# A change to a kernel

A Trainium2 kernel in Tile. Each change is traced through the code before it is run; then its result is given, and at the end why.

## The inputs

From the reference program:

~~~python
kernel_name = 'mk_decoder_preln_d2_seqx_r4_3b2358'
~~~

The reference program's inputs, by name, type and shape:

~~~text
x: float32 [16, 112, 512]
ctx_2048: float32 [16, 375, 512]
mask_BxSx4224_bf0: bool [16, 112, 1056]
L0_attn_weight_qkv: float32 [768, 512]
L0_attn_weight_proj: float32 [512, 512]
L0_xattn_ln_w: float32 [512]
L0_xattn_ln_b: float32 [512]
L0_xattn_wq: float32 [2048, 512]
L0_xattn_wq_scale: float32 []
L0_xattn_q_in_scale: float32 [512]
L0_xattn_wqx: float32 [2048, 512]
L0_xattn_wqx_scale: float32 []
L0_xattn_qx_in_scale: float32 [512]
L0_xattn_wk: float32 [1024, 512]
L0_xattn_wk_scale: float32 []
L0_xattn_k_in_scale: float32 [512]
L0_xattn_wv: float32 [1024, 512]
L0_xattn_wv_scale: float32 []
L0_xattn_v_in_scale: float32 [512]
L0_xattn_w_kv_x: float32 [2048, 512]
L0_xattn_qln_w: float32 [128]
L0_xattn_qln_b: float32 [128]
L0_xattn_kln_w: float32 [128]
L0_xattn_kln_b: float32 [128]
L0_xattn_qxln_w: float32 [128]
L0_xattn_qxln_b: float32 [128]
L0_xattn_kxln_w: float32 [128]
L0_xattn_kxln_b: float32 [128]
L0_xattn_wproj: float32 [512, 4096]
L0_xattn_proj_w_scale: float32 []
L0_xattn_proj_in_scale: float32 []
L0_xattn_proj_smooth: float32 [4096]
L0_ffn_gate_w: float32 [512, 8]
L0_ffn_w1: float32 [8, 512, 448]
L0_ffn_w2: float32 [8, 448, 512]
L0_ffn_w3: float32 [8, 512, 448]
L0_ffn_sw1: float32 [512, 448]
L0_ffn_sw2: float32 [448, 512]
L0_ffn_sw3: float32 [512, 448]
L0_ffn_expert_bias: float32 [8]
L1_attn_Wq: float32 [512, 512]
L1_attn_bq: float32 [512]
L1_attn_Wk: float32 [512, 512]
L1_attn_bk: float32 [512]
L1_attn_Wv: float32 [512, 512]
L1_attn_bv: float32 [512]
L1_attn_Wo: float32 [512, 512]
L1_attn_bo: float32 [512]
L1_xattn_wq: float32 [512, 512]
L1_xattn_wk: float32 [512, 512]
L1_xattn_wv: float32 [512, 512]
L1_xattn_wo: float32 [512, 512]
L1_ffn_W_up: float32 [2048, 512]
L1_ffn_W_gate: float32 [2048, 512]
L1_ffn_W_down: float32 [512, 2048]
~~~

## The kernel

This version passes the check below. Parts that the changes do not touch are left out, as marked.

~~~python
import math
from contextlib import ExitStack
import concourse.bass as bass
import concourse.tile as tile
from concourse import mybir
from concourse._compat import with_exitstack
from concourse.masks import make_identity
F32 = mybir.dt.float32
BF16 = mybir.dt.bfloat16
U16 = mybir.dt.uint16
AF = mybir.ActivationFunctionType
ALU = mybir.AluOpType
AX = mybir.AxisListType
PSUM = bass.MemoryType.PSUM
DRAM = bass.MemoryType.DRAM
P = 128
B, S, D = 16, 112, 512
SC = 375
CC = 125
NCH = 3
KC = D // P
GB = 4
NB = B // GB
NT = GB * S
E, HID = 8, 448
HC = 112
FQ = 4
SLOTS, SLOT = 4, 6144
NEG = -1.0e30
EPS = 1e-5
ROUND = 1.5 * 2.0**23
FP8_MAX = 448.0
V_LNW, V_LNB, V_INS, V_QLN, V_KLN, V_QXLN, V_KXLN, V_SMOOTH, V_BQ, V_BK, V_END = (
    0, 4, 8, 24, 26, 28, 30, 32, 64, 68, 72,
)
S_WQ, S_WK, S_WV, S_WQX, S_PIN, S_PW, S_END = 0, 1, 2, 3, 4, 5, 6
def bc(ap, shape):
    return ap.to_broadcast(shape)
class Ctx:
    pass
def chunks(slot, at, c, n, rows=P):
    return slot[:rows, at : at + c * n].rearrange("p (c n) -> p c n", c=c)
def row_stats(k, rows, t):
    nc, n = k.nc, len(rows)
    st = k.small.tile([t, n, 6], F32, tag="bn_st", name="bn_st")
    mv = k.small.tile([t, n, 2], F32, tag="bn_mv", name="bn_mv")
    rs = k.small.tile([t, n], F32, tag="bn_rs", name="bn_rs")
    for i, r in enumerate(rows):
        nc.vector.bn_stats(st[:, i, :], r)
        nc.vector.bn_aggr(mv[:, i, :], st[:, i, :])
    nc.scalar.activation(rs, mv[:, :, 1], AF.Sqrt, bias=k.eps[:t])
    nc.vector.reciprocal(rs, rs)
    return mv, rs
def normalize(k, dst, src, mv, rs, i):
    k.nc.vector.tensor_scalar(
        dst, src, mv[:, i, 0:1], rs[:, i : i + 1], ALU.subtract, ALU.mult
    )
def transposed(k, src, t):
    ps = k.psum.tile([P, KC, t], F32, tag="tr", name="ps_xt", bufs=2)
    for c in range(KC):
        k.nc.tensor.transpose(ps[:, c, :], src[:, c * P : (c + 1) * P], k.ident[:t, :t])
    return ps
def block_xt(k, wk, rows, t):
    nc = k.nc
    xt = wk.tile([P, KC, len(rows) * t], F32, tag="xt", name="xt", bufs=2)
    mv, rs = row_stats(k, rows, t)
    for i, r in enumerate(rows):
        xn = wk.tile([t, D], F32, tag="xn", name="xn", bufs=2)
        normalize(k, xn, r, mv, rs, i)
        nc.scalar.copy(xt[:, :, i * t : (i + 1) * t], transposed(k, xn, t))
    return xt
def softmax_rows(k, wk, ps, t, n, kk, scale, mask):
    nc = k.nc
    sc = wk.tile([t, n, kk], F32, tag="sm_s", name="sm_s", bufs=3)
    mx = k.small.tile([t, n], F32, tag="sm_m", name="sm_m")
    sm = k.small.tile([t, n], F32, tag="sm_d", name="sm_d")
# ... lines 77 to 80 left out
        src, scale = sc, 1.0
    else:
        src = ps
    nc.vector.tensor_reduce(mx, src, AX.X, ALU.max)
    nc.vector.tensor_tensor(sc, src, bc(mx.unsqueeze(2), [t, n, kk]), ALU.subtract)
    nc.scalar.activation(sc, sc, AF.Exp, scale=scale)
# ... lines 87 to 90 left out
def narrow_heads(k, wk, xt, t, ng, qw, q_evac, kw, k_evac, v_of, scale, mask):
    nc, n = k.nc, ng * t
    at = wk.tile([P, KC, GB * t], F32, tag="at", name="at", bufs=2)
    for g in range(KC):
        qp = k.psum.tile([P, 512], F32, tag="mm", name="ps_q", bufs=3)
# ... lines 96 to 99 left out
        qt = wk.tile([P, GB * t], F32, tag="qt", name="qt", bufs=2)
        q_evac(qt[:, :n], qp[:, :n], g)
        kp = k.psum.tile([P, 512], F32, tag="mm", name="ps_k", bufs=3)
# ... lines 103 to 113 left out
        for i in range(ng):
            tok = slice(i * t, (i + 1) * t)
            ps = k.psum.tile([t, 4, t], F32, tag="sc", name="ps_s", bufs=2)
            nc.tensor.matmul(ps, qt[:, tok], kd[:, :, tok], start=True, stop=True)
            pr = softmax_rows(k, wk, ps, t, 4, t, scale, mask)
            pt = k.psum.tile([t, 4, t], F32, tag="tr", name="ps_pt", bufs=2)
            for j in range(4):
                nc.tensor.transpose(pt[:, j, :], pr[:, j, :], k.ident[:t, :t])
            ptt = wk.tile([t, 4, t], F32, tag="ptt", name="ptt", bufs=2)
            nc.scalar.copy(ptt, pt)
            av = k.psum.tile([P, t], F32, tag="acc", name="ps_av", bufs=1)
# ... lines 125 to 131 left out
def out_rows(k, at, w, i, t, nk=KC):
    po = k.psum.tile([t, D], F32, tag="mm", name="ps_o", bufs=3)
    for c in range(nk):
        k.nc.tensor.matmul(
            po, at[:, c, i * t : (i + 1) * t], w[:, c, :], start=c == 0, stop=c == nk - 1
        )
    return po
def diagonals(k, pool, n):
    k.diag, k.n_diag = [], 0
    for i in range(2):
        kd = pool.tile([P, 4, n], F32, tag=f"kd{i}", name=f"kd{i}")
        k.nc.gpsimd.memset(kd, 0.0)
        k.diag.append(kd)
def stage_attn0(k):
    nc, slot = k.nc, k.slots["attn0", 0]
# ... lines 147 to 150 left out
    with k.tc.tile_pool(name="s1", bufs=1) as wk:
        mask = wk.tile([P, P], F32, tag="mask", name="mask")
# ... lines 153 to 162 left out
        diagonals(k, wk, GB * P)
        def keep(dst, src, *_):
            nc.scalar.copy(dst, src)
        def keep_k(dst, src, g, j):
            (nc.vector.tensor_copy if j % 2 else nc.scalar.copy)(dst, src)
        total = B * S // P
        rows = [k.x_rows[:, i, :] for i in range(total)]
        for i, row in enumerate(rows):
            nc.scalar.dma_start(out=row, in_=k.a["x_sb"][i * P : (i + 1) * P, :])
        for t0 in range(0, total, GB):
            ng = min(GB, total - t0)
            xt = block_xt(k, wk, rows[t0 : t0 + ng], P)
            vn = wk.tile([P, GB, P], F32, tag="vn", name="vn", bufs=2)
            for i in range(ng):
                pv = k.psum.tile([P, P], F32, tag="mm", name="ps_v", bufs=3)
# ... lines 178 to 198 left out
def load_residual(k):
    rows = k.x_dram.rearrange("(s b) d -> b s d", b=B)
    for b in range(B):
        k.nc.sync.dma_start(out=k.x[:, b, :], in_=rows[b])
def to_fp8(k, y, m, t):
    nc = k.nc
    nc.vector.tensor_scalar(y, y, FP8_MAX, -FP8_MAX, ALU.min, ALU.max)
    nc.vector.tensor_scalar(m.bitcast(U16), y.bitcast(U16), 0x7F80, None, ALU.bitwise_and)
    nc.vector.tensor_scalar(m, m, 2.0**-6, 1.5 * 2.0**20, ALU.max, ALU.mult)
    nc.vector.tensor_tensor(t, y, m, ALU.add)
    nc.vector.tensor_tensor(t, t, m, ALU.subtract)
def head_norm(k, wk, x, t, n):
    nc = k.nc
    mean = k.small.tile([t, n], F32, tag=f"hn_m{n}", name="hn_m")
    var = k.small.tile([t, n], F32, tag=f"hn_v{n}", name="hn_v")
    sq = wk.tile([t, n, P], F32, tag="sq", name="sq", bufs=1)
# ... lines 215 to 221 left out
    nc.gpsimd.tensor_tensor(x, x, bc(var.unsqueeze(2), [t, n, P]), ALU.mult)
def scaled_shift(k, dst, src, at):
    k.nc.scalar.activation(
        dst, src, AF.Identity, bias=k.vec[:, at + 1 : at + 2], scale=k.vec[:, at : at + 1]
    )
def project_heads(k, wk, av, acc, wp, h0, first, last):
    nc = k.nc
    y = wk.tile([P, 4, S], BF16, tag="cat_y", name="cat_y", bufs=2)
    m = wk.tile([P, 4, S], BF16, tag="cat_m", name="cat_m", bufs=2)
    t = wk.tile([P, 4, S], F32, tag="cat_t", name="cat_t", bufs=2)
    nc.vector.tensor_tensor(
        y, av, bc(k.r_smooth[:, h0 : h0 + 4].unsqueeze(2), [P, 4, S]), ALU.mult
    )
    to_fp8(k, y, m, t)
    for h in range(4):
        nc.tensor.matmul(
            acc, t[:, h, :], wp[:, h, :], start=first and h == 0, stop=last and h == 3
        )
def add_scaled(k, b, acc):
    k.nc.vector.scalar_tensor_tensor(
        k.x[:, b, :], acc, k.c_proj[:S], k.x[:, b, :], ALU.mult, ALU.add
    )
def stage_fp8_self(k):
    nc = k.nc
    slots = [k.slots["self", q] for q in range(4)]
    with k.tc.tile_pool(name="s2a", bufs=1) as wk:
        for b in range(B):
            z = k.x[:, b, :]
            for i in range(2):
                mv, rs = row_stats(k, [z], S)
                xn = wk.tile([S, D], F32, tag=f"xn{i}", name=f"xn{i}", bufs=2)
# ... lines 253 to 255 left out
            ln = wk.tile([P, KC, S], F32, tag="ln", name="ln", bufs=2)
# ... lines 257 to 260 left out
            y = wk.tile(sh, BF16, tag="xq_y", name="xq_y")
            m = wk.tile(sh, BF16, tag="xq_m", name="xq_m")
            xq = wk.tile(sh, F32, tag="xq", name="xq", bufs=2)
# ... lines 264 to 268 left out
            acc = k.psum.tile([S, D], F32, tag="acc", name="ps_acc", bufs=1)
            for q in range(4):
# ... lines 271 to 274 left out
                qk = wk.tile([S, 6, P], F32, tag="qk", name="qk", bufs=2)
                v = wk.tile([S, 2, P], F32, tag="v", name="v", bufs=2)
                pq = k.psum.tile([S, 512], F32, tag="mm", name="ps_q", bufs=3)
# ... lines 278 to 283 left out
                pkv = k.psum.tile([S, 4, P], F32, tag="mm", name="ps_kv", bufs=3)
# ... lines 285 to 297 left out
                qt = wk.tile([P, 4, S], F32, tag="qt", name="qt", bufs=2)
                kt = wk.tile([P, 2, S], F32, tag="kt", name="kt", bufs=2)
                for dst, h0, n, at in ((qt, 0, 4, V_QLN), (kt, 4, 2, V_KLN)):
                    ps = k.psum.tile([P, n, S], F32, tag="tr", name="ps_t", bufs=2)
# ... lines 302 to 304 left out
                ps = k.psum.tile([S, 4, S], F32, tag="sc", name="ps_s", bufs=2)
# ... lines 306 to 310 left out
                pt = k.psum.tile([S, 4, S], F32, tag="tr", name="ps_pt", bufs=2)
                for h in range(4):
                    nc.tensor.transpose(pt[:, h, :], pr[:, h, :], k.ident[:S, :S])
                ptt = wk.tile([S, 4, S], F32, tag="ptt", name="ptt", bufs=2)
                nc.scalar.copy(ptt, pt)
                av = k.psum.tile([P, 4, S], F32, tag="mm", name="ps_av", bufs=3)
# ... lines 317 to 325 left out
def exp_rows(k, dst, src, scale, sums):
    nc, t = k.nc, dst.shape[0]
    mx = k.small.tile([t, 1], F32, tag="ex_m", name="ex_m", bufs=4)
    nc.vector.tensor_reduce(mx, src, AX.X, ALU.max)
    nc.vector.tensor_scalar(mx, mx, -scale, None, ALU.mult)
    nc.scalar.activation(dst, src, AF.Exp, bias=mx, scale=scale, accum_out=sums)
def stage_fp8_cross(k):
    nc = k.nc
    slots = [k.slots["cross", q] for q in range(4)]
    scale = 1.0 / math.sqrt(P)
    with k.tc.tile_pool(name="s2b", bufs=1) as wk:
        for b in range(B):
            xq = wk.tile([P, KC, S], F32, tag="xq", name="xq", bufs=2)
            nc.sync.dma_start(out=xq, in_=k.xqx_dram[b])
            ct = wk.tile([P, KC, SC], F32, tag="ct", name="ct", bufs=2)
            nc.sync.dma_start(out=ct, in_=k.a["ctx_t"][b])
            acc = k.psum.tile([S, D], F32, tag="acc", name="ps_acc", bufs=1)
            for q in range(4):
# ... lines 344 to 346 left out
                qn = wk.tile([S, 4, P], F32, tag="qn", name="qn", bufs=2)
                kn = wk.tile([CC, 2 * NCH, P], F32, tag="kn", name="kn", bufs=2)
                vn = wk.tile([CC, NCH, 2, P], F32, tag="vn", name="vn", bufs=2)
                pq = k.psum.tile([S, 512], F32, tag="mm", name="ps_q", bufs=3)
# ... lines 351 to 356 left out
                for ch in range(NCH):
                    pkv = k.psum.tile([CC, 4, P], F32, tag="mm", name="ps_kv", bufs=3)
# ... lines 359 to 367 left out
                qt = wk.tile([P, 4, S], F32, tag="qt", name="qt", bufs=2)
                ps = k.psum.tile([P, 4, S], F32, tag="tr", name="ps_t", bufs=2)
# ... lines 370 to 372 left out
                kt = wk.tile([P, 2, SC], F32, tag="kt", name="kt", bufs=2)
                for g in range(2):
                    ps = k.psum.tile([P, NCH, CC], F32, tag="tr", name="ps_t", bufs=2)
# ... lines 376 to 380 left out
                sums = k.small.tile([S, 4], F32, tag="cx_s", name="cx_s")
                heads = []
                for h in range(4):
                    ps = k.psum.tile([S, SC], F32, tag="sc", name="ps_s", bufs=2)
                    nc.tensor.matmul(ps, qt[:, h, :], kt[:, h // 2, :], start=True, stop=True)
                    pr = wk.tile([S, SC], F32, tag="pr", name="pr", bufs=6)
                    exp_rows(k, pr, ps, scale, sums[:, h : h + 1])
                    heads.append(pr)
                nc.vector.reciprocal(sums, sums)
                for h in range(4):
                    nc.vector.tensor_scalar(
                        heads[h], heads[h], sums[:, h : h + 1], None, ALU.mult
                    )
                ptt = wk.tile([CC, NCH, 4, S], F32, tag="ptt", name="ptt", bufs=1)
                for ch in range(NCH):
                    pt = k.psum.tile([CC, 4, S], F32, tag="tr", name="ps_pt", bufs=2)
                    for h in range(4):
                        nc.tensor.transpose(
                            pt[:, h, :], heads[h][:, ch * CC : (ch + 1) * CC], k.ident[:S, :S]
                        )
                    nc.scalar.copy(ptt[:, ch], pt)
                av = k.psum.tile([P, 4, S], F32, tag="mm", name="ps_av", bufs=3)
                for g in range(2):
                    for ch in range(NCH):
# ... lines 405 to 408 left out
                        )
                project_heads(k, wk, av, acc, wp, 16 + 4 * q, q == 0, q == 3)
                if b == B - 1:
                    load_next(k)
            add_scaled(k, b, acc)
def gates(k, wk, xts, gt):
    nc = k.nc
    gw = wk.tile([P, KC, E], F32, tag="gw", name="gw")
    nc.sync.dma_start(out=gw, in_=k.a["L0_ffn_gate_w"].rearrange("(c p) e -> p c e", p=P))
    bias = wk.tile([S, E], F32, tag="gbias", name="gbias")
    nc.sync.dma_start(out=bias, in_=k.a["gate_bias"].partition_broadcast(S))
    sh = [S, B, E]
    new = lambda n: wk.tile(sh, F32, tag=n, name=n)
    one = lambda n: wk.tile([S, B], F32, tag=n, name=n)
    io, s, bs, eq, c, sel = (new(f"g_{n}") for n in ("io", "s", "bs", "eq", "c", "sel"))
    m, d = one("g_m"), one("g_d")
    nc.gpsimd.iota(
        io, pattern=[[0, B], [1, E]], base=0, channel_multiplier=0,
        allow_small_or_imprecise_dtypes=True,
    )
    ps = k.psum.tile(sh, F32, tag="acc", name="ps_g", bufs=1)
    for b in range(B):
        for c4 in range(KC):
            nc.tensor.matmul(
                ps[:, b, :], xts[:, c4, b * S : (b + 1) * S], gw[:, c4, :],
                start=c4 == 0, stop=c4 == KC - 1,
            )
    wide = lambda v: bc(v.unsqueeze(2), sh)
    nc.vector.tensor_reduce(m, ps, AX.X, ALU.max)
    nc.vector.tensor_tensor(s, ps, wide(m), ALU.subtract)
    nc.scalar.activation(s, s, AF.Exp)
    nc.vector.tensor_reduce(d, s, AX.X, ALU.add)
    nc.vector.reciprocal(d, d)
    nc.vector.tensor_tensor(s, s, wide(d), ALU.mult)
    nc.vector.tensor_tensor(bs, s, bc(bias.unsqueeze(1), sh), ALU.add)
    for i in range(2):
        nc.vector.tensor_reduce(m, bs, AX.X, ALU.max)
        nc.vector.tensor_tensor(eq, bs, wide(m), ALU.is_equal)
        nc.vector.scalar_tensor_tensor(c, eq, -64.0, io, ALU.mult, ALU.add)
        nc.vector.tensor_reduce(d, c, AX.X, ALU.min)
        nc.vector.tensor_tensor(eq, c, wide(d), ALU.is_equal)
        if i == 0:
            nc.vector.tensor_copy(sel, eq)
            nc.vector.scalar_tensor_tensor(bs, eq, NEG, bs, ALU.mult, ALU.add)
        else:
            nc.vector.tensor_tensor(sel, sel, eq, ALU.add)
    nc.vector.tensor_tensor(s, s, sel, ALU.mult)
    for g in range(NB):
        pt = k.psum.tile([E, NT], F32, tag="tr", name="ps_gt", bufs=2)
        for i in range(GB):
            nc.tensor.transpose(
                pt[:, i * S : (i + 1) * S], s[:, g * GB + i, :], k.ident[:S, :S]
            )
        nc.vector.tensor_copy(gt[:, g * NT : (g + 1) * NT], pt)
def stage_moe(k):
    nc = k.nc
    with k.tc.tile_pool(name="s3", bufs=1) as wk:
        xt = wk.tile([P, KC, B * S], F32, tag="xts", name="xts")
        for g in range(NB):
            rows = [k.x[:, g * GB + i, :] for i in range(GB)]
            mv, rs = row_stats(k, rows, S)
            for i in range(GB):
                b = g * GB + i
                xn = wk.tile([S, D], F32, tag="xn", name="xn", bufs=2)
                normalize(k, xn, rows[i], mv, rs, i)
                nc.scalar.copy(xt[:, :, b * S : (b + 1) * S], transposed(k, xn, S))
        pick = wk.tile([E, E, P], F32, tag="pick", name="pick")
        nc.gpsimd.memset(pick, 1.0)
        nc.gpsimd.affine_select(
            out=pick, in_=pick, pattern=[[-1, E], [0, P]], compare_op=ALU.is_equal, fill=0.0,
            base=0, channel_multiplier=1,
        )
        gt = wk.tile([E, B * S], F32, tag="gt", name="gt")
        for e in range(-1, E):
            slot = k.slots["expert", e]
            if e == 0:
                gates(k, wk, xt, gt)
            w1 = chunks(slot, 0, KC, HID)
            w3 = chunks(slot, KC * HID, KC, HID)
            w2 = chunks(slot, 2 * KC * HID, 4, D, HC)
            for g in range(NB):
                tok = slice(g * NT, (g + 1) * NT)
                xs = xt[:, :, tok]
                if e >= 0:
                    pg = k.psum.tile([P, NT], F32, tag="acc", name="ps_pg", bufs=1)
                    nc.tensor.matmul(pg, pick[:, e, :], gt[:, tok], start=True, stop=True)
                    xs = wk.tile([P, KC, NT], F32, tag="xs", name="xs", bufs=2)
                    nc.vector.tensor_tensor(
                        xs, xt[:, :, tok], bc(pg.unsqueeze(1), [P, KC, NT]), ALU.mult
                    )
                h = wk.tile([HC, 4, NT], F32, tag="h", name="h", bufs=2)
                for f in range(4):
                    cols = slice(f * HC, (f + 1) * HC)
                    p1 = k.psum.tile([HC, NT], F32, tag="sc", name="ps_1", bufs=2)
                    p3 = k.psum.tile([HC, NT], F32, tag="tr", name="ps_3", bufs=2)
                    for pp, w in ((p1, w1), (p3, w3)):
                        for c in range(KC):
                            nc.tensor.matmul(
                                pp, w[:, c, cols], xs[:, c, :], start=c == 0, stop=c == 3
                            )
                    sl = wk.tile([HC, NT], F32, tag="xn", name="sl", bufs=2)
                    nc.scalar.activation(sl, p1, AF.Silu)
                    nc.vector.tensor_tensor(h[:, f, :], sl, p3, ALU.mult)
                for i in range(GB):
                    b = g * GB + i
                    po = out_rows(k, h, w2, i, S, 4)
                    nc.vector.tensor_tensor(k.x[:, b, :], k.x[:, b, :], po, ALU.add)
            load_next(k)
def stage_attn1(k):
    nc = k.nc
    wq, wkk = (chunks(k.slots["attn1", 0], 2048 * i, KC, D) for i in range(2))
    wv, wo = (chunks(k.slots["attn1", 1], 2048 * i, KC, D) for i in range(2))
    root = 1.0 / math.sqrt(math.sqrt(32.0))
    with k.tc.tile_pool(name="s4", bufs=1) as wk:
        mask = wk.tile([S, S], F32, tag="mask", name="mask")
        nc.gpsimd.memset(mask, 0.0)
        nc.gpsimd.affine_select(
            out=mask, in_=mask, pattern=[[-1, S]], compare_op=ALU.is_ge, fill=NEG,
            base=0, channel_multiplier=1,
        )
        rows = wk.tile([S, 2, D], F32, tag="rows", name="rows")
        nc.sync.dma_start(out=rows, in_=k.a["attn1_rows"].partition_broadcast(S))
        diagonals(k, wk, NT)
        def q_evac(dst, src, g):
            nc.vector.tensor_scalar(
                dst, src, k.vec[:, V_BQ + g : V_BQ + g + 1], root, ALU.add, ALU.mult
            )
        def k_evac(dst, src, g, j):
            bias = k.vec[32 * j : 32 * j + 32, V_BK + g : V_BK + g + 1]
            nc.vector.tensor_scalar(dst, src, bias, root, ALU.add, ALU.mult)
        for g in range(NB):
            xt = block_xt(k, wk, [k.x[:, g * GB + i, :] for i in range(GB)], S)
            vn = wk.tile([S, GB, D], F32, tag="vn", name="vn")
            for i in range(GB):
                pv = out_rows(k, xt, wv, i, S)
                nc.vector.tensor_tensor(vn[:, i, :], pv, rows[:, 0, :], ALU.add)
            at = narrow_heads(
                k, wk, xt, S, GB,
                lambda c, h: wq[:, c, h * P : (h + 1) * P], q_evac,
                lambda c, h: wkk[:, c, h * P : (h + 1) * P], k_evac,
                lambda i, h, j: vn[:, i, h * P + 32 * j : h * P + 32 * j + 32],
                1.0, mask,
            )
            for i in range(GB):
                b = g * GB + i
                po = out_rows(k, at, wo, i, S)
                ob = wk.tile([S, D], F32, tag="ob", name="ob", bufs=2)
                nc.vector.tensor_tensor(ob, po, rows[:, 1, :], ALU.add)
                nc.gpsimd.tensor_tensor(k.x[:, b, :], k.x[:, b, :], ob, ALU.add)
    load_next(k)
    load_next(k)
def stage_cross1(k):
# ... lines 561 to 563 left out
    scale = 1.0 / math.sqrt(D)
    with k.tc.tile_pool(name="s5", bufs=1) as wk:
        for g in range(NB):
            xt = block_xt(k, wk, [k.x[:, g * GB + i, :] for i in range(GB)], S)
            qt = wk.tile([P, KC, NT], F32, tag="qt", name="qt")
            kt = wk.tile([P, KC, NT], F32, tag="kt", name="kt")
            for n, (dst, w) in enumerate(((qt, wq), (kt, wkk))):
                for f in range(KC):
                    pp = k.psum.tile([P, NT], F32, tag="mm", name="ps_p", bufs=3)
# ... lines 573 to 580 left out
            for i in range(GB):
                b = g * GB + i
                tok = slice(i * S, (i + 1) * S)
                ct = wk.tile([P, KC, SC], F32, tag="ct", name="ct", bufs=2)
                nc.sync.dma_start(out=ct, in_=k.a["ctx_t"][b])
                cn = wk.tile([CC, NCH, D], F32, tag="cn", name="cn", bufs=2)
# ... lines 587 to 589 left out
                vn = wk.tile([S, D], F32, tag="vn", name="vn", bufs=2)
                nc.scalar.copy(vn, out_rows(k, xt, wv, i, S))
                ps = k.psum.tile([S, SC + S], F32, tag="sc", name="ps_s", bufs=2)
# ... lines 593 to 600 left out
                pr = wk.tile([S, SC + S], F32, tag="pr", name="pr", bufs=2)
                sums = k.small.tile([S, 1], F32, tag="c1_s", name="c1_s")
# ... lines 603 to 605 left out
                pt = k.psum.tile([CC, 4, S], F32, tag="tr", name="ps_pt", bufs=2)
# ... lines 607 to 611 left out
                ptt = wk.tile([CC, 4, S], F32, tag="ptt", name="ptt", bufs=2)
                nc.scalar.copy(ptt[:, :NCH, :], pt[:, :NCH, :])
                nc.vector.tensor_copy(ptt[:S, NCH, :], pt[:S, NCH, :])
                av = k.psum.tile([P, KC, S], F32, tag="acc", name="ps_av", bufs=1)
# ... lines 616 to 624 left out
                at = wk.tile([P, KC, S], F32, tag="at", name="at", bufs=2)
# ... lines 626 to 629 left out
def stage_ffn(k):
    nc = k.nc
    slots = [k.slots["ffn", q] for q in range(FQ)]
    with k.tc.tile_pool(name="s6", bufs=1) as wk:
        sums = wk.tile([P, 3, FQ], F32, tag="sums", name="sums")
# ... lines 635 to 639 left out
        tot = wk.tile([P, 3], F32, tag="tot", name="tot")
        nc.vector.tensor_reduce(tot, sums, AX.X, ALU.add)
        ones = wk.tile([P, P], F32, tag="ones", name="ones")
        nc.gpsimd.memset(ones, 1.0)
        pt = k.psum.tile([P, 3], F32, tag="acc", name="ps_tot", bufs=1)
        nc.tensor.matmul(pt, ones, tot, start=True, stop=True)
        sc = wk.tile([P, 3], F32, tag="scale", name="scale")
        rc = wk.tile([P, 3], F32, tag="rscale", name="rscale")
        nc.vector.tensor_scalar(sc, pt, 1.0 / (4 * D * D), 1e-8, ALU.mult, ALU.add)
        nc.vector.reciprocal(rc, sc)
        def ternary(q, m):
            w = slots[q][:, 2048 * m : 2048 * (m + 1)]
            t = wk.tile([P, 2048], F32, tag="tern", name="tern", bufs=2)
            nc.vector.tensor_scalar(t, w, rc[:, m : m + 1], ROUND, ALU.mult, ALU.add)
            nc.vector.tensor_scalar(t, t, ROUND, 1.0, ALU.subtract, ALU.min)
            nc.vector.tensor_scalar(t, t, -1.0, sc[:, m : m + 1], ALU.max, ALU.mult)
            nc.gpsimd.tensor_tensor(t, t, w, ALU.subtract)
            nc.gpsimd.tensor_tensor(w, w, t, ALU.add)
        for g in range(NB):
            xt = block_xt(k, wk, [k.x[:, g * GB + i, :] for i in range(GB)], S)
            hs = []
            for q in range(FQ):
# ... lines 662 to 666 left out
                h = wk.tile([P, 4, NT], F32, tag="h", name="h", bufs=5)
                for f in range(4):
                    cols = slice(f * P, (f + 1) * P)
                    pu = k.psum.tile([P, NT], F32, tag="sc", name="ps_u", bufs=2)
                    pg = k.psum.tile([P, NT], F32, tag="tr", name="ps_g", bufs=2)
                    for pp, w in ((pu, wu), (pg, wg)):
                        for c in range(KC):
                            nc.tensor.matmul(
                                pp, w[:, c, cols], xt[:, c, :], start=c == 0, stop=c == 3
                            )
                    sl = wk.tile([P, NT], F32, tag="sl", name="sl", bufs=2)
                    nc.scalar.activation(sl, pu, AF.Silu)
                    nc.vector.tensor_tensor(h[:, f, :], sl, pg, ALU.mult)
                hs.append(h)
            if g == 0:
                for q in range(FQ):
                    ternary(q, 2)
            for i in range(GB):
                b = g * GB + i
                po = k.psum.tile([S, D], F32, tag="mm", name="ps_o", bufs=3)
                for q in range(FQ):
                    wd = chunks(slots[q], 4096, 4, D)
                    for f in range(4):
                        nc.tensor.matmul(
                            po, hs[q][:, f, i * S : (i + 1) * S], wd[:, f, :],
                            start=q == 0 and f == 0, stop=q == FQ - 1 and f == 3,
                        )
                xo = wk.tile([S, D], F32, tag="xo", name="xo", bufs=2)
                nc.vector.tensor_tensor(xo, po, k.x[:, b, :], ALU.add)
                nc.sync.dma_start(out=k.out[b], in_=xo)
def load_next(k):
    if not k.loads:
        return
    what, i = k.loads.pop(0)
    if what == "expert":
        pre, at = ("L0_ffn_w", i) if i >= 0 else ("L0_ffn_sw", slice(None))
        w1, w2, w3 = (k.a[f"{pre}{n}"][at] for n in (1, 2, 3))
        parts = [
            w1.rearrange("(c p) n -> p c n", p=P),
            w3.rearrange("(c p) n -> p c n", p=P),
            w2.rearrange("(c p) n -> p c n", p=HC),
        ]
    else:
        w = k.a[f"{what}_w"][i]
        n = w.shape[-1]
        parts = [w[:, at : min(at + 2048, n)] for at in range(0, n, 2048)]
    slot = k.wpool.tile([P, SLOT], F32, tag="slot", name=f"w_{what}", bufs=SLOTS)
    at = 0
    for src in parts:
        rows, n = src.shape[0], src.free_size()
        dst = slot[:rows, at : at + n]
        if len(src.shape) == 3:
            dst = dst.rearrange("p (c n) -> p c n", c=src.shape[1])
        k.nc.sync.dma_start(out=dst, in_=src)
        at += n
    k.slots[what, i] = slot
LOADS = (
    [("attn0", 0)]
    + [("self", q) for q in range(4)]
    + [("cross", q) for q in range(4)]
    + [("expert", e) for e in range(-1, E)]
    + [(what, i) for what in ("attn1", "cross1") for i in range(2)]
    + [("ffn", q) for q in range(FQ)]
)
STAGES = (
# ... lines 732 to 735 left out
def program(ctx: ExitStack, tc: tile.TileContext, a, out):
    nc = tc.nc
    k = Ctx()
    k.tc, k.nc, k.a, k.out, k.slots, k.loads = tc, nc, a, out, {}, list(LOADS)
    const = ctx.enter_context(tc.tile_pool(name="const", bufs=1))
    k.wpool = ctx.enter_context(tc.tile_pool(name="weights", bufs=1))
    k.small = ctx.enter_context(tc.tile_pool(name="small", bufs=3))
    k.psum = ctx.enter_context(tc.tile_pool(name="psum", bufs=1, space=PSUM))
    dram = ctx.enter_context(tc.tile_pool(name="dram", bufs=1, space=DRAM))
    k.x_dram = dram.tile([B * S, D], F32, tag="x_dram", name="x_dram")
    k.xqx_dram = dram.tile([B, P, KC, S], F32, tag="xqx_dram", name="xqx_dram")
    k.ident = const.tile([P, P], F32, tag="ident", name="ident")
    make_identity(nc, k.ident)
    k.eps = const.tile([P, 1], F32, tag="eps", name="eps")
    nc.gpsimd.memset(k.eps, EPS)
    k.vec = const.tile([P, V_END], F32, tag="vec", name="vec")
    nc.scalar.dma_start(out=k.vec, in_=a["vecs"])
    k.scal = const.tile([P, S_END], F32, tag="scal", name="scal")
    nc.scalar.dma_start(out=k.scal, in_=a["scalars"].partition_broadcast(P))
    k.r_ins = const.tile([P, 16], F32, tag="r_ins", name="r_ins")
    nc.vector.reciprocal(k.r_ins, k.vec[:, V_INS : V_INS + 16])
    k.r_smooth = const.tile([P, 32], F32, tag="r_smooth", name="r_smooth")
    nc.vector.reciprocal(k.r_smooth, k.vec[:, V_SMOOTH : V_SMOOTH + 32])
    k.c_proj = const.tile([P, 1], F32, tag="c_proj", name="c_proj")
    nc.vector.tensor_tensor(
        k.c_proj, k.scal[:, S_PIN : S_PIN + 1], k.scal[:, S_PW : S_PW + 1], ALU.mult
    )
    k.x_rows = const.tile([P, B, D], F32, tag="x", name="x")
    k.x = k.x_rows[:S]
    for _ in range(SLOTS):
        load_next(k)
    for stage in STAGES:
        stage(k)
def laid_out(i):
    import numpy as np
    c = np.ascontiguousarray
    def kxm(w):
        n, kk = w.shape
        return w.T.reshape(kk // P, P, n).transpose(1, 0, 2)
    def pack(*parts):
        return np.concatenate([w.reshape(P, -1) for w in parts], axis=1)
    qkv = i["L0_attn_weight_qkv"].reshape(4, 192, D)
    q0, k0, v0 = (qkv[:, lo:hi].reshape(-1, D) for lo, hi in ((0, 128), (128, 160), (160, 192)))
    wkv, wproj = i["L0_xattn_w_kv_x"], i["L0_xattn_wproj"]
    up, gate, down = (i[f"L1_ffn_W_{n}"] for n in ("up", "gate", "down"))
    def four(w, q):
        n = w.shape[0] // 4
        return w[n * q : n * (q + 1)]
    def self_w(q):
        return pack(
            kxm(four(i["L0_xattn_wq"], q)), kxm(four(i["L0_xattn_wk"], q)),
            kxm(four(i["L0_xattn_wv"], q)), kxm(wproj[:, 512 * q : 512 * (q + 1)]),
        )
    def cross_w(q):
        kv = np.concatenate([four(wkv[:1024], q), four(wkv[1024:], q)])
        at = 2048 + 512 * q
        return pack(kxm(four(i["L0_xattn_wqx"], q)), kxm(kv), kxm(wproj[:, at : at + 512]))
    def ffn_w(q):
        return pack(kxm(four(up, q)), kxm(four(gate, q)), kxm(down[:, 512 * q : 512 * (q + 1)]))
    cols = [i["L0_xattn_ln_w"], i["L0_xattn_ln_b"]]
    cols += [i[f"L0_xattn_{n}_in_scale"] for n in ("q", "k", "v", "qx")]
    cols += [i[f"L0_xattn_{n}ln_{x}"] for n in ("q", "k", "qx", "kx") for x in "wb"]
    cols += [i["L0_xattn_proj_smooth"], i["L1_attn_bq"], i["L1_attn_bk"]]
    scalars = ("wq_scale", "wk_scale", "wv_scale", "wqx_scale", "proj_in_scale", "proj_w_scale")
    got = {
        "x_sb": i["x"].transpose(1, 0, 2).reshape(B * S, D),
        "ctx_2048": i["ctx_2048"],
        "ctx_t": i["ctx_2048"].transpose(0, 2, 1).reshape(B, KC, P, SC).transpose(0, 2, 1, 3),
        "attn0_w": pack(kxm(q0), kxm(k0), kxm(v0), kxm(i["L0_attn_weight_proj"]))[None],
        "self_w": np.stack([self_w(q) for q in range(4)]),
        "cross_w": np.stack([cross_w(q) for q in range(4)]),
        "ffn_w": np.stack([ffn_w(q) for q in range(FQ)]),
        "vecs": np.concatenate([v.reshape(-1, P).T for v in cols], axis=1),
        "scalars": np.stack([i[f"L0_xattn_{n}"].reshape(()) for n in scalars])[None],
        "gate_bias": i["L0_ffn_expert_bias"][None],
        "attn1_rows": np.stack([i["L1_attn_bv"], i["L1_attn_bo"]])[None],
    }
    for what, names in (("attn1", "Wq Wk Wv Wo"), ("cross1", "wq wk wv wo")):
        w = [kxm(i[f"L1_{what.replace('cross', 'xattn')[:-1]}_{n}"]) for n in names.split()]
        got[f"{what}_w"] = np.stack([pack(*w[:2]), pack(*w[2:])])
    for n in ("gate_w", "w1", "w2", "w3", "sw1", "sw2", "sw3"):
        got[f"L0_ffn_{n}"] = i[f"L0_ffn_{n}"]
    return {n: c(v) for n, v in got.items()}
def kernel(**inputs):
    import numpy as np
    import concourse.bacc as bacc
    from concourse.bass_utils import run_bass_kernel_spmd
    arrays = laid_out({n: np.asarray(v) for n, v in inputs.items()})
    nc = bacc.Bacc("TRN2", target_bir_lowering=False, num_devices=1)
    a = {
        n: nc.dram_tensor(f"in_{n}", v.shape, mybir.dt.from_np(v.dtype), kind="ExternalInput").ap()
        for n, v in arrays.items()
    }
    out = nc.dram_tensor("out", (B, S, D), F32, kind="ExternalOutput").ap()
    with tile.TileContext(nc) as tc:
        program(tc, a, out)
    r = run_bass_kernel_spmd(nc, [{f"in_{n}": v for n, v in arrays.items()}], core_ids=[0])
    return r.results[0]["out"]
~~~

## The check

Each version is built for the chip and then run in the instruction-level simulator with its race detector on. The run must end, and the outputs must be finite and agree with the reference within bounds. A version can fail by a data race, a semaphore race, a deadlock, NaN or inf, wrong values, a read of memory that it has not written, or a refusal by the build. The simulator fills memory that was never written with NaN and refuses most reads of bytes that still belong to an earlier tile. Tile gives a tile its slot at its first write; tiles of one tag take their slots in the order in which the code first writes them, while other ready work may be reordered; a deadlock over slots is found when the kernel is built. The race detector takes semaphore waits and drains, with what follows from them, as order. Queue order serves between TensorE's matmuls and transposes, except in the row-tile case below; on another engine it does not order a compute instruction's write after an earlier compute instruction's read, whatever the distance. It also counts as data races, when nothing orders them, two engines on one PSUM bank and 32-partition quadrant, reads included; two matmuls from different row tiles of one tiling mode into one bank and quadrant; and two Pool instructions in which different Q7 cores both read or both write the same 16 partitions, the cores being counted from each operand's start partition. A wait on an engine's compute instruction covers its earlier compute instructions. Most reads of SBUF or PSUM bytes last written under another tensor's name are refused, padding included.

## Change 1, to the kernel above

~~~diff
--- before.py
+++ after.py
@@ -8,6 +8,7 @@
 F32 = mybir.dt.float32
 BF16 = mybir.dt.bfloat16
 U16 = mybir.dt.uint16
+I32 = mybir.dt.int32
 AF = mybir.ActivationFunctionType
 ALU = mybir.AluOpType
 AX = mybir.AxisListType
@@ -24,6 +25,8 @@
 NT = GB * S
 E, HID = 8, 448
 HC = 112
+MW = 2 * KC * HID + 4 * D
+MT = (2 * B * S + E * (P - 1)) // P
 FQ = 4
 SLOTS, SLOT = 4, 6144
 NEG = -1.0e30
@@ -408,10 +411,10 @@
                             start=ch == 0, stop=ch == NCH - 1,
                         )
                 project_heads(k, wk, av, acc, wp, 16 + 4 * q, q == 0, q == 3)
-                if b == B - 1:
+                if b == B - 1 and q == 0:
                     load_next(k)
             add_scaled(k, b, acc)
-def gates(k, wk, xts, gt):
+def gates(k, wk, xts):
     nc = k.nc
     gw = wk.tile([P, KC, E], F32, tag="gw", name="gw")
     nc.sync.dma_start(out=gw, in_=k.a["L0_ffn_gate_w"].rearrange("(c p) e -> p c e", p=P))
@@ -420,7 +423,7 @@
     sh = [S, B, E]
     new = lambda n: wk.tile(sh, F32, tag=n, name=n)
     one = lambda n: wk.tile([S, B], F32, tag=n, name=n)
-    io, s, bs, eq, c, sel = (new(f"g_{n}") for n in ("io", "s", "bs", "eq", "c", "sel"))
+    io, s, bs, c = (new(f"g_{n}") for n in ("io", "s", "bs", "c"))
     m, d = one("g_m"), one("g_d")
     nc.gpsimd.iota(
         io, pattern=[[0, B], [1, E]], base=0, channel_multiplier=0,
@@ -441,25 +444,187 @@
     nc.vector.reciprocal(d, d)
     nc.vector.tensor_tensor(s, s, wide(d), ALU.mult)
     nc.vector.tensor_tensor(bs, s, bc(bias.unsqueeze(1), sh), ALU.add)
+    hot, gate = [], []
     for i in range(2):
         nc.vector.tensor_reduce(m, bs, AX.X, ALU.max)
-        nc.vector.tensor_tensor(eq, bs, wide(m), ALU.is_equal)
-        nc.vector.scalar_tensor_tensor(c, eq, -64.0, io, ALU.mult, ALU.add)
+        nc.vector.tensor_tensor(c, bs, wide(m), ALU.is_equal)
+        nc.vector.scalar_tensor_tensor(c, c, -64.0, io, ALU.mult, ALU.add)
         nc.vector.tensor_reduce(d, c, AX.X, ALU.min)
+        eq, g = new(f"g_eq{i}"), one(f"g_g{i}")
         nc.vector.tensor_tensor(eq, c, wide(d), ALU.is_equal)
         if i == 0:
-            nc.vector.tensor_copy(sel, eq)
             nc.vector.scalar_tensor_tensor(bs, eq, NEG, bs, ALU.mult, ALU.add)
-        else:
-            nc.vector.tensor_tensor(sel, sel, eq, ALU.add)
-    nc.vector.tensor_tensor(s, s, sel, ALU.mult)
-    for g in range(NB):
-        pt = k.psum.tile([E, NT], F32, tag="tr", name="ps_gt", bufs=2)
-        for i in range(GB):
-            nc.tensor.transpose(
-                pt[:, i * S : (i + 1) * S], s[:, g * GB + i, :], k.ident[:S, :S]
-            )
-        nc.vector.tensor_copy(gt[:, g * NT : (g + 1) * NT], pt)
+        nc.vector.tensor_tensor(c, s, eq, ALU.mult)
+        nc.vector.tensor_reduce(g, c, AX.X, ALU.add)
+        hot.append(eq)
+        gate.append(g)
+    return hot, gate
+def prefix(k, wk, x, n, tag):
+    step, i = 1, 0
+    while step < n:
+        y = wk.tile(list(x.shape), F32, tag=f"{tag}{i % 2}", name=tag)
+        k.nc.vector.tensor_copy(y[:, :step], x[:, :step])
+        k.nc.vector.tensor_tensor(y[:, step:], x[:, step:], x[:, : n - step], ALU.add)
+        x, step, i = y, 2 * step, i + 1
+    return x
+def routes(k, wk, hot, gate):
+    nc = k.nc
+    sh = [S, B, E]
+    new = lambda n, shape, dt=F32: wk.tile(shape, dt, tag=n, name=n)
+    sel = new("g_c", sh)
+    nc.vector.tensor_tensor(sel, hot[0], hot[1], ALU.add)
+    lower, ones = new("lower", [S, S]), new("ones", [S, S])
+    nc.gpsimd.memset(ones, 1.0)
+    nc.gpsimd.affine_select(
+        out=lower, in_=ones, pattern=[[1, S]], compare_op=ALU.is_gt, fill=0.0,
+        base=0, channel_multiplier=-1,
+    )
+    within = k.psum.tile(sh, F32, tag="acc", name="ps_w", bufs=1)
+    nc.tensor.matmul(within, lower, sel, start=True, stop=True)
+    rank = new("g_s", sh)
+    nc.vector.tensor_copy(rank, within)
+    per_b = k.psum.tile(sh, F32, tag="acc", name="ps_b", bufs=1)
+    nc.tensor.matmul(per_b, ones, sel, start=True, stop=True)
+    tot = new("g_tot", sh)
+    nc.vector.tensor_copy(tot, per_b)
+    cum = prefix(k, wk, tot, B, "g_cum")
+    nc.vector.tensor_tensor(rank[:, 1:], rank[:, 1:], cum[:, : B - 1], ALU.add)
+    steps = new("g_st", [S, B])
+    nc.gpsimd.iota(
+        steps, pattern=[[P, B]], base=0, channel_multiplier=0, allow_small_or_imprecise_dtypes=True
+    )
+    over = new("g_over", [S, E, B])
+    nc.vector.tensor_tensor(
+        over, bc(cum[:, B - 1].unsqueeze(2), [S, E, B]), bc(steps.unsqueeze(1), [S, E, B]),
+        ALU.is_gt,
+    )
+    nt = new("g_nt", [S, E])
+    nc.vector.tensor_reduce(nt, over, AX.X, ALU.add)
+    end = prefix(k, wk, nt, E, "g_end")
+    first = new("g_first", [S, E])
+    nc.vector.tensor_tensor(first, end, nt, ALU.subtract)
+    tiles = new("g_ti", [S, MT])
+    nc.gpsimd.iota(
+        tiles, pattern=[[1, MT]], base=0, channel_multiplier=0, allow_small_or_imprecise_dtypes=True
+    )
+    past = new("g_past", [1, MT, E])
+    nc.vector.tensor_tensor(
+        past, bc(tiles[:1].unsqueeze(2), [1, MT, E]), bc(end[:1].unsqueeze(1), [1, MT, E]), ALU.is_ge
+    )
+    exp_f, exp_i = new("g_ef", [1, MT]), new("g_ei", [1, MT], I32)
+    nc.vector.tensor_reduce(exp_f, past, AX.X, ALU.add)
+    nc.vector.tensor_scalar(exp_i, exp_f, E - 1.0, None, ALU.min)
+    lane = new("g_lane", [S, P])
+    nc.gpsimd.iota(
+        lane, pattern=[[1, P]], base=0, channel_multiplier=0, allow_small_or_imprecise_dtypes=True
+    )
+    token = new("g_tok", [S, B])
+    nc.gpsimd.iota(
+        token, pattern=[[S, B]], base=0, channel_multiplier=1, allow_small_or_imprecise_dtypes=True
+    )
+    tab = k.psum.tile([P, 2, MT], F32, tag="acc", name="ps_tab", bufs=1)
+    slots = []
+    for i in range(2):
+        r, f, t, pos = (new(f"g_{n}{i}", [S, B]) for n in "rftp")
+        w = new("g_bs", sh)
+        nc.vector.tensor_tensor(w, hot[i], rank, ALU.mult)
+        nc.vector.tensor_reduce(r, w, AX.X, ALU.add)
+        nc.vector.tensor_tensor(w, hot[i], bc(first.unsqueeze(1), sh), ALU.mult)
+        nc.vector.tensor_reduce(f, w, AX.X, ALU.add)
+        nc.vector.tensor_scalar(t, r, -63.5, 1.0 / P, ALU.add, ALU.mult)
+        nc.vector.tensor_scalar(t, t, ROUND, ROUND, ALU.add, ALU.subtract)
+        nc.vector.scalar_tensor_tensor(pos, t, -float(P), r, ALU.mult, ALU.add)
+        nc.vector.tensor_tensor(t, t, f, ALU.add)
+        slot = new(f"g_slot{i}", [S, B], I32)
+        nc.vector.scalar_tensor_tensor(slot, t, float(P), pos, ALU.mult, ALU.add)
+        slots.append(slot)
+        what = new(f"g_what", [S, B, 2, MT])
+        at = what[:, :, 0, :]
+        nc.vector.tensor_tensor(
+            at, bc(t.unsqueeze(2), [S, B, MT]), bc(tiles.unsqueeze(1), [S, B, MT]), ALU.is_equal
+        )
+        for n, v in ((1, gate[i]), (0, token)):
+            nc.vector.tensor_tensor(
+                what[:, :, n, :], at, bc(v.unsqueeze(2), [S, B, MT]), ALU.mult
+            )
+        for g in range(NB):
+            place = wk.tile([S, GB, P], F32, tag="place", name="place", bufs=2)
+            nc.vector.tensor_tensor(
+                place, bc(pos[:, g * GB : (g + 1) * GB].unsqueeze(2), [S, GB, P]),
+                bc(lane.unsqueeze(1), [S, GB, P]), ALU.is_equal,
+            )
+            for j in range(GB):
+                b = g * GB + j
+                nc.tensor.matmul(
+                    tab, place[:, j, :], what[:, b], start=i == 0 and b == 0,
+                    stop=i == 1 and b == B - 1,
+                )
+    idx, weight = new("g_idx", [P, MT], I32), new("g_w", [P, MT])
+    nc.vector.tensor_copy(idx, tab[:, 0, :])
+    nc.vector.tensor_copy(weight, tab[:, 1, :])
+    return idx, weight, slots, exp_i
+def gather(k, dst, src, idx):
+    k.nc.gpsimd.indirect_dma_start(
+        out=dst, out_offset=None, in_=src, in_offset=bass.IndirectOffsetOnAxis(ap=idx, axis=0)
+    )
+def moe_weights(slot):
+    return (
+        chunks(slot, 0, KC, HID), chunks(slot, KC * HID, KC, HID),
+        chunks(slot, 2 * KC * HID, 4, D, HC),
+    )
+def shared_expert(k, wk, xt, g):
+    nc = k.nc
+    w1, w3, w2 = moe_weights(k.slots["shared", 0])
+    tok = slice(g * NT, (g + 1) * NT)
+    hs = []
+    for f in range(4):
+        cols = slice(f * HC, (f + 1) * HC)
+        p1 = k.psum.tile([HC, NT], F32, tag="sc", name="ps_1", bufs=2)
+        p3 = k.psum.tile([HC, NT], F32, tag="mm", name="ps_3", bufs=3)
+        for pp, w in ((p1, w1), (p3, w3)):
+            for c in range(KC):
+                nc.tensor.matmul(pp, w[:, c, cols], xt[:, c, tok], start=c == 0, stop=c == 3)
+        sl = wk.tile([P, NT], F32, tag="sl", name="sl", bufs=2)
+        h = wk.tile([P, NT], F32, tag="h", name="h", bufs=5)
+        nc.scalar.activation(sl[:HC], p1, AF.Silu)
+        nc.vector.tensor_tensor(h[:HC], sl[:HC], p3, ALU.mult)
+        hs.append(h)
+    for i in range(GB):
+        b = g * GB + i
+        po = k.psum.tile([S, D], F32, tag="mm", name="ps_o", bufs=3)
+        for f in range(4):
+            nc.tensor.matmul(
+                po, hs[f][:HC, i * S : (i + 1) * S], w2[:, f, :], start=f == 0, stop=f == 3
+            )
+        nc.vector.tensor_tensor(k.x[:, b, :], k.x[:, b, :], po, ALU.add)
+def expert_tile(k, wk, j, slot, idx, weight):
+    nc = k.nc
+    w1, w3, w2 = moe_weights(slot)
+    xg = wk.tile([P, D], F32, tag="row", name="xg", bufs=5)
+    gather(k, xg, k.xn_dram, idx[:, j : j + 1])
+    xt = wk.tile([P, KC, P], F32, tag="xgt", name="xgt", bufs=2)
+    nc.scalar.copy(xt, transposed(k, xg, P))
+    p1 = k.psum.tile([P, HID], F32, tag="sc", name="ps_1", bufs=2)
+    p3 = k.psum.tile([P, HID], F32, tag="mm", name="ps_3", bufs=3)
+    for pp, w in ((p1, w1), (p3, w3)):
+        for c in range(KC):
+            nc.tensor.matmul(pp, xt[:, c, :], w[:, c, :], start=c == 0, stop=c == 3)
+    gate = weight[:, j : j + 1]
+    sl = wk.tile([P, HID], F32, tag="sl", name="sl", bufs=2)
+    h = wk.tile([P, HID], F32, tag="h", name="h", bufs=5)
+    nc.scalar.activation(sl, p1, AF.Silu, scale=gate)
+    nc.vector.scalar_tensor_tensor(h, p3, gate, sl, ALU.mult, ALU.mult)
+    ps = k.psum.tile([HC, 4, P], F32, tag="tr", name="ps_ht", bufs=2)
+    for f in range(4):
+        nc.tensor.transpose(ps[:, f, :], h[:, f * HC : (f + 1) * HC], k.ident)
+    ht = wk.tile([HC, 4, P], F32, tag="ht", name="ht", bufs=2)
+    nc.vector.tensor_copy(ht, ps)
+    po = k.psum.tile([P, D], F32, tag="mm", name="ps_y", bufs=3)
+    for f in range(4):
+        nc.tensor.matmul(po, ht[:, f, :], w2[:, f, :], start=f == 0, stop=f == 3)
+    y = wk.tile([P, D], F32, tag="row", name="y", bufs=5)
+    nc.scalar.copy(y, po)
+    nc.scalar.dma_start(out=k.y_dram[j * P : (j + 1) * P, :], in_=y)
 def stage_moe(k):
     nc = k.nc
     with k.tc.tile_pool(name="s3", bufs=1) as wk:
@@ -469,51 +634,34 @@
             mv, rs = row_stats(k, rows, S)
             for i in range(GB):
                 b = g * GB + i
-                xn = wk.tile([S, D], F32, tag="xn", name="xn", bufs=2)
+                xn = wk.tile([P, D], F32, tag="row", name="xn", bufs=5)[:S]
                 normalize(k, xn, rows[i], mv, rs, i)
+                nc.scalar.dma_start(out=k.xn_dram[b * S : (b + 1) * S, :], in_=xn)
                 nc.scalar.copy(xt[:, :, b * S : (b + 1) * S], transposed(k, xn, S))
-        pick = wk.tile([E, E, P], F32, tag="pick", name="pick")
-        nc.gpsimd.memset(pick, 1.0)
-        nc.gpsimd.affine_select(
-            out=pick, in_=pick, pattern=[[-1, E], [0, P]], compare_op=ALU.is_equal, fill=0.0,
-            base=0, channel_multiplier=1,
-        )
-        gt = wk.tile([E, B * S], F32, tag="gt", name="gt")
-        for e in range(-1, E):
-            slot = k.slots["expert", e]
-            if e == 0:
-                gates(k, wk, xt, gt)
-            w1 = chunks(slot, 0, KC, HID)
-            w3 = chunks(slot, KC * HID, KC, HID)
-            w2 = chunks(slot, 2 * KC * HID, 4, D, HC)
-            for g in range(NB):
-                tok = slice(g * NT, (g + 1) * NT)
-                xs = xt[:, :, tok]
-                if e >= 0:
-                    pg = k.psum.tile([P, NT], F32, tag="acc", name="ps_pg", bufs=1)
-                    nc.tensor.matmul(pg, pick[:, e, :], gt[:, tok], start=True, stop=True)
-                    xs = wk.tile([P, KC, NT], F32, tag="xs", name="xs", bufs=2)
-                    nc.vector.tensor_tensor(
-                        xs, xt[:, :, tok], bc(pg.unsqueeze(1), [P, KC, NT]), ALU.mult
-                    )
-                h = wk.tile([HC, 4, NT], F32, tag="h", name="h", bufs=2)
-                for f in range(4):
-                    cols = slice(f * HC, (f + 1) * HC)
-                    p1 = k.psum.tile([HC, NT], F32, tag="sc", name="ps_1", bufs=2)
-                    p3 = k.psum.tile([HC, NT], F32, tag="tr", name="ps_3", bufs=2)
-                    for pp, w in ((p1, w1), (p3, w3)):
-                        for c in range(KC):
-                            nc.tensor.matmul(
-                                pp, w[:, c, cols], xs[:, c, :], start=c == 0, stop=c == 3
-                            )
-                    sl = wk.tile([HC, NT], F32, tag="xn", name="sl", bufs=2)
-                    nc.scalar.activation(sl, p1, AF.Silu)
-                    nc.vector.tensor_tensor(h[:, f, :], sl, p3, ALU.mult)
-                for i in range(GB):
-                    b = g * GB + i
-                    po = out_rows(k, h, w2, i, S, 4)
-                    nc.vector.tensor_tensor(k.x[:, b, :], k.x[:, b, :], po, ALU.add)
+        hot, gate = gates(k, wk, xt)
+        idx, weight, slots, expert = routes(k, wk, hot, gate)
+        for g in range(NB // 2):
+            shared_expert(k, wk, xt, g)
+        k.order = [n for n in range(SLOTS) if n != k.order[k.turn]]
+        for j in range(MT):
+            e = nc.sync.value_load(expert[:, j : j + 1], min_val=0, max_val=E - 1)
+            slot = new_slot(k, "expert")
+            nc.sync.dma_start(
+                out=slot[:, : MW], in_=k.a["moe_w"][bass.ds(e, 1)].rearrange("o p n -> (o p) n")
+            )
+            expert_tile(k, wk, j, slot, idx, weight)
+        for g in range(NB // 2, NB):
+            shared_expert(k, wk, xt, g)
+        for _ in range(3):
             load_next(k)
+        rest = [k.order[(k.turn + 1 + n) % 3] for n in range(3)]
+        k.order, k.turn = [n for n in range(SLOTS) if n not in rest] + rest, -1
+        for b in range(B):
+            for slot in slots:
+                y = wk.tile([P, D], F32, tag="row", name="yg", bufs=5)[:S]
+                gather(k, y, k.y_dram, slot[:, b : b + 1])
+                nc.vector.tensor_tensor(k.x[:, b, :], k.x[:, b, :], y, ALU.add)
+        load_next(k)
 def stage_attn1(k):
     nc = k.nc
     wq, wkk = (chunks(k.slots["attn1", 0], 2048 * i, KC, D) for i in range(2))
@@ -694,37 +842,28 @@
                 xo = wk.tile([S, D], F32, tag="xo", name="xo", bufs=2)
                 nc.vector.tensor_tensor(xo, po, k.x[:, b, :], ALU.add)
                 nc.sync.dma_start(out=k.out[b], in_=xo)
+def new_slot(k, what):
+    k.turn = (k.turn + 1) % len(k.order)
+    return k.wpool.tile([P, SLOT], F32, tag=f"slot{k.order[k.turn]}", name=f"w_{what}")
 def load_next(k):
     if not k.loads:
         return
     what, i = k.loads.pop(0)
-    if what == "expert":
-        pre, at = ("L0_ffn_w", i) if i >= 0 else ("L0_ffn_sw", slice(None))
-        w1, w2, w3 = (k.a[f"{pre}{n}"][at] for n in (1, 2, 3))
-        parts = [
-            w1.rearrange("(c p) n -> p c n", p=P),
-            w3.rearrange("(c p) n -> p c n", p=P),
-            w2.rearrange("(c p) n -> p c n", p=HC),
-        ]
-    else:
-        w = k.a[f"{what}_w"][i]
-        n = w.shape[-1]
-        parts = [w[:, at : min(at + 2048, n)] for at in range(0, n, 2048)]
-    slot = k.wpool.tile([P, SLOT], F32, tag="slot", name=f"w_{what}", bufs=SLOTS)
+    w = k.a[f"{what}_w"][i]
+    n = w.shape[-1]
+    parts = [w[:, at : min(at + 2048, n)] for at in range(0, n, 2048)]
+    slot = new_slot(k, what)
     at = 0
     for src in parts:
-        rows, n = src.shape[0], src.free_size()
-        dst = slot[:rows, at : at + n]
-        if len(src.shape) == 3:
-            dst = dst.rearrange("p (c n) -> p c n", c=src.shape[1])
-        k.nc.sync.dma_start(out=dst, in_=src)
+        n = src.shape[1]
+        k.nc.sync.dma_start(out=slot[:, at : at + n], in_=src)
         at += n
     k.slots[what, i] = slot
 LOADS = (
     [("attn0", 0)]
     + [("self", q) for q in range(4)]
     + [("cross", q) for q in range(4)]
-    + [("expert", e) for e in range(-1, E)]
+    + [("shared", 0)]
     + [(what, i) for what in ("attn1", "cross1") for i in range(2)]
     + [("ffn", q) for q in range(FQ)]
 )
@@ -737,12 +876,15 @@
     nc = tc.nc
     k = Ctx()
     k.tc, k.nc, k.a, k.out, k.slots, k.loads = tc, nc, a, out, {}, list(LOADS)
+    k.order, k.turn = list(range(SLOTS)), -1
     const = ctx.enter_context(tc.tile_pool(name="const", bufs=1))
     k.wpool = ctx.enter_context(tc.tile_pool(name="weights", bufs=1))
     k.small = ctx.enter_context(tc.tile_pool(name="small", bufs=3))
     k.psum = ctx.enter_context(tc.tile_pool(name="psum", bufs=1, space=PSUM))
     dram = ctx.enter_context(tc.tile_pool(name="dram", bufs=1, space=DRAM))
     k.x_dram = dram.tile([B * S, D], F32, tag="x_dram", name="x_dram")
+    k.xn_dram = dram.tile([B * S, D], F32, tag="xn_dram", name="xn_dram")
+    k.y_dram = dram.tile([MT * P, D], F32, tag="y_dram", name="y_dram")
     k.xqx_dram = dram.tile([B, P, KC, S], F32, tag="xqx_dram", name="xqx_dram")
     k.ident = const.tile([P, P], F32, tag="ident", name="ident")
     make_identity(nc, k.ident)
@@ -813,8 +955,13 @@
     for what, names in (("attn1", "Wq Wk Wv Wo"), ("cross1", "wq wk wv wo")):
         w = [kxm(i[f"L1_{what.replace('cross', 'xattn')[:-1]}_{n}"]) for n in names.split()]
         got[f"{what}_w"] = np.stack([pack(*w[:2]), pack(*w[2:])])
-    for n in ("gate_w", "w1", "w2", "w3", "sw1", "sw2", "sw3"):
-        got[f"L0_ffn_{n}"] = i[f"L0_ffn_{n}"]
+    def expert_w(w1, w3, w2):
+        w2 = np.pad(w2.reshape(4, HC, D).transpose(1, 0, 2), ((0, P - HC), (0, 0), (0, 0)))
+        return pack(kxm(w1.T), kxm(w3.T), w2)
+    w1, w2, w3, sw1, sw2, sw3 = (i[f"L0_ffn_{n}"] for n in ("w1", "w2", "w3", "sw1", "sw2", "sw3"))
+    got["L0_ffn_gate_w"] = i["L0_ffn_gate_w"]
+    got["shared_w"] = expert_w(sw1, sw3, sw2)[None]
+    got["moe_w"] = np.stack([expert_w(w1[e], w3[e], w2[e]) for e in range(E)])
     return {n: c(v) for n, v in got.items()}
 def kernel(**inputs):
     import numpy as np
~~~

### Trace

1. The diff, in order.
   - Adds `I32`, `MW` = 3584+2048 = 5632 and `MT` = (3584+1016)//128 = 35.
   - The cross stage calls `load_next` once, at b=15, q=0.
   - `gates` returns two one-hots and two gate columns. The `gt` transposes and `pick` go.
   - New: `prefix`, `routes` (PSUM tag `acc`, many `g_*` tags, `place`, `g_what`), `gather`, `moe_weights`, `shared_expert` (`sc`, `mm`, `sl`, `h`) and `expert_tile` (`row`, `xgt`, `ht`, `sc`, `mm`, `tr`).
   - `stage_moe` writes `xn_dram`, loads 35 expert slots by register, stores `y_dram` and gathers back.
   - Weight slots become tags `slot0`..`slot3`. `LOADS` shrinks, and `laid_out` packs `shared_w` and `moe_w`.

2. Do the slots line up? `new_slot` sends attn0 to 0 and self0..2 to 1, 2, 3. The attn0 call is left out; the four `self` slots imply one load, self3 to 0. The calls in fp8_self are left out too; with four, cross0..3 go to 1, 2, 3, 0. At b=15, q=0, shared goes to slot1, whose cross0 has just had its last use.
   - In `stage_moe`, turn=1 and `k.order[k.turn]`=1, so order becomes [0,2,3] and shared is kept out whatever the earlier counts were.
   - j=0: turn 2, slot3. j=1: slot0. j=2: slot2. j=17: (1+18)%3=1, slot2. j=34: (1+35)%3=0, slot0.
   - Three loads follow: attn1/0 to slot2, attn1/1 to slot3, cross1/0 to slot0. Then `rest` = [2,3,0], order = [1,2,3,0], turn = -1, and cross1/1 goes to slot1 after the last shared read.
   - attn1's two calls put ffn0 in 2 and ffn1 in 3, over finished attn1 weights. Each reuse has its last reader earlier in the code.

3. Can the sync queue block itself? Expert j's DMA waits for the reader of j-3. That reader needs PE, Activation, Vector and a Pool gather, and none of these needs a later sync DMA. The attn1 loads wait on expert tiles 32 to 34. No cycle.

4. Is `MT` large enough? The tiles needed are the sum of ceil(n_e/128), at most (3584+8·127)/128 = 35.9, so 35. The `over` count compares the total with 0,128,...,1920; the largest n_e is 1792, which gives 14 tiles. Enough.

5. Ranks. `lower` keeps ones where f-p>0, and the matmul computes lhsT.T @ rhs, so `within[f]` sums tokens p<f. `per_b` gives the same column totals on all 112 partitions. `prefix` over 16 takes steps 1, 2, 4, 8 on tags 0,1,0,1. The third `y` reuses the first, whose last read was in the second trip. `cum` is inclusive, so `rank[:, 1:] += cum[:, :B-1]` is the exclusive rank.

6. Does rounding split tile and lane correctly? r=0: -63.5/128 = -0.496, t=0. r=127: 0.496, t=0. r=128: 0.504, t=1. r=1791: 13.496, t=13, pos=127. The add and subtract of ROUND share one instruction; the Trainium skill describes each VectorE slice as a full fp32 ALU, so the rounding happens between them. `first = end - nt`, then slot = (t+f)·128+pos, below 4480.

7. Table contents. `at` is consumed first for the gate, then overwritten by `at*token`; that order keeps the mask. token = b·112+p, matching the `xn_dram` rows. The 32 matmuls into `tab` start only at i=0,b=0 and stop at i=1,b=15. [P,2,35] is 280 bytes, one bank, and no other `acc` tile is opened in between, so no other start flag clears its bits. An unfilled lane gets idx 0 and weight 0: a valid row and a zero result. No NaN arises there.

8. Could reused tags hold live data? `sel` takes `g_c` after the second gate reduction; `rank` takes `g_s` after `s*eq`; `w` takes `g_bs` after selection has ended. The second `g_what` waits for the first's matmuls. `place` has two buffers. Those owners are finished.

9. Expert arithmetic. The old code scaled x by the gate before both products. The new one has silu(gate·p1) and p3·gate·sl, which is the same. `scale=gate` is a [P,1] SBUF pointer, legal on ScalarE; `h` has one PSUM tensor input. `h` slices of 112 transpose to [112,128] parts of one 2 KiB bank, and w2 is packed as rows f·112+p, agreeing. `expert_w` pads to 128 rows, but only `[:HC]` is read. `kxm(w1.T)` restores the former (c p) layout.

10. Expert choice. `past` counts end<=j and is capped at 7 before the int32 store. The `value_load` bounds are 0..7, and `slot[:, :MW]` takes 5632 of 6144 columns. Unneeded trailing tiles use expert 7 with zero weights and still write their `y_dram` rows, so all 4480 rows are written.

11. DRAM order. `xn_dram` is written from the scalar queue and read by Pool gathers; `y_dram` the same way. The Trainium skill says DMAs on queues are not ordered without the completion semaphore. Both are Tile tiles, passed as the whole `in_`, so the dependency is on every writer, and index tiles are ordinary SBUF tiles. Destinations are plain rows, so no repeated scatter index arises.

12. Partial tiles. `xn`, `yg` use `row[:S]`, read only there; `sl[:HC]` and `h[:HC]` likewise. `xg` and `y` fill 128 rows. Five `row` buffers cover at most a few live at once, and the four `h` of a shared group fit in five. PSUM stays 3+2+2+1 = 8 banks.

13. Space. New s3 in bytes: xts 28672, row 10240, sl 3584, h 8960, xgt 4096, ht 4096, place 4096, g_what 4480, and the other gate and route tiles about 9760 with 32-byte padding: 77984. Const is 33856, weights 98304, and the small pool 1376, giving 211520 against about 208 KiB. As a cross-check, unchanged s6 takes at least 79008 (xt 14336, xn 4096, tern 16384, h 35840, sl 3584, xo 4096, small 672) over the same base, and it builds. s3 therefore fits.

14. Pool rules. The iotas, memset and `affine_select` start at partition 0, so cores agree; no Pool operand is in PSUM. Row-tile conflicts: the matmuls into `tab` all take K=112 from partition 0, one row tile.

15. Weighing: no failure follows from the printed lines. The riskiest new access is the gather of `y_dram` after 35 scalar-queue stores, closed by the tracked DRAM tile together with the write of every row. Remaining doubt lies in the register-addressed load and the left-out load calls. The forecast is a pass.

Verdict before the run: it passes the check (chance of passing: 79 in 100).

### Result

The version passed the check. It also gave the right result on a Trainium2 chip.

## Why change 1 passed

A near version deadlocked:

~~~text
DeadlockException: Deadlock detected!
Tile w_ffn_19857 (needed by I-19858, InstDMACopy from kernel.py::859) is waiting for a slot of tag 'slot0' of pool 'weights' (bufs=1); all of that tag's slots are held by w_cross1_17127.
Tile w_expert_17750 (needed by I-17751, InstDMACopy from kernel.py::649) is waiting for a slot of tag 'slot2' of pool 'weights' (bufs=1); all of that tag's slots are held by w_attn1_16835.
If the tiles on a line above must be live at the same time, raise bufs= for their tag or give some of them another tag.
  line 977, in kernel: with tile.TileContext(nc) as tc:
~~~

From that version to this one:

~~~diff
--- before.py
+++ after.py
@@ -412,5 +412,5 @@
                         )
                 project_heads(k, wk, av, acc, wp, 16 + 4 * q, q == 0, q == 3)
-                if b == B - 1:
+                if b == B - 1 and q == 0:
                     load_next(k)
             add_scaled(k, b, acc)
~~~

The fragile place is `k.order = [n for n in range(SLOTS) if n != k.order[k.turn]]`. It removes whichever slot was loaded last, so it protects the shared expert only if `shared` is the most recent load. `if b == B - 1 and q == 0:` ensures that. Taking the loads before it as attn0 in slot 0, self in 1, 2, 3, 0 and cross in 1, 2, 3, 0, that single call puts shared in slot1. The experts then rotate over slots 0, 2 and 3, whose earlier readers stand earlier in the code.

Without `and q == 0`, four calls run: shared to slot1, attn1 to slots 2 and 3, cross1 to slot0. The rule then removes slot0, and `order` becomes [1, 2, 3] with turn 0. The first expert therefore takes slot2, still held by attn1 weights that are read only in `stage_attn1`. That is the message's `w_expert_17750` waiting for `w_attn1_16835`. After 35 experts the three loads go to slots 1, 2, 3, and the next, the third ffn load, goes to slot0, held by cross1: `w_ffn_19857`.

The deciding rule comes from the message: a one-buffer tag gives no slot while its holder is live. With the condition, every reuse follows its holder's last reader in code order, and the build ended.

The trace in hindsight. The forecast was right. Step 2 decided it: it followed the slots through experts, attn1, cross1 and ffn, and its indices recount correctly.

One claim there is false: "shared is kept out whatever the earlier counts were". It is kept out only when shared is the last load. Three further calls in the near version made the removed slot slot0, and left slot1 in the expert rotation. Step 3 also slips, without effect, in saying that the attn1 loads wait on expert tiles 32 to 34: by the slots of step 2 they wait on tiles 32 and 33, and the cross1 load waits on tile 34.

The slot numbers rested partly on load calls in left-out lines; the near message's slot2 and slot0 fit that count. The space sum recounts to 77984 for the stage and 211520 in all, partly from left-out lines, and the build settles that it fits. The doubt over the register-addressed load is settled by the simulator pass and, separately, by the chip's right result.

To carry over. When a change excludes the latest slot from a rotation by position, count the prefetch calls made before it, loop repetitions included, and check that the excluded slot holds the weights still needed and that the remaining slots hold none read later.
